# Reordering the seven Winograd products of the fast gate pairs, with the accumulator tiles, Silu hand-offs, operand-sum order and sign extraction that follow them

A Trainium2 kernel in raw Bass, reviewed for correctness before it was run.

## The reference

~~~python
import numpy as np
import jax
import jax.numpy as jnp
def _softmax(x, axis=-1):
    return jax.nn.softmax(x, axis=axis)
def _gelu(x):
    return jax.nn.gelu(x, approximate=True)
def _silu(x):
    return jax.nn.silu(x)
def _sigmoid(x):
    return jax.nn.sigmoid(x)
def _layernorm(x, axis=-1, eps=1e-05):
    m = jnp.mean(x, axis=axis, keepdims=True)
    v = jnp.var(x, axis=axis, keepdims=True)
    return (x - m) / jnp.sqrt(v + eps)
def _scatter_add(tgt, idx, src, axis=0):
    return tgt.at[idx].add(src)
def _segment_sum(src, seg, n):
    return jax.ops.segment_sum(src, seg, n)
kernel_name = 'mk_prb_d1_jaxref_r4_38bd3c'
def setup_inputs(seed: int=0):
    np.random.seed(seed)
    _w = jnp.asarray
    def _L0_attn_setup():
        import jax, jax.numpy as jnp
        import numpy as np
        K_FACTOR = 0.5
        key = jax.random.key(seed)
        k1, k2, k3, k4 = jax.random.split(key, 4)
        B, S, H, I = (1, 512, 1024, 2752)
        x = jax.random.normal(k1, (B, S, H), dtype=jnp.float32)
        w_gate = jax.random.normal(k2, (I, H), dtype=jnp.float32) * 0.02
        w_up = jax.random.normal(k3, (I, H), dtype=jnp.float32) * 0.02
        w_down = jax.random.normal(k4, (H, I), dtype=jnp.float32) * 0.02
        return {'x': x, 'w_gate': w_gate, 'w_up': w_up, 'w_down': w_down}
    _L0_attn_in = _L0_attn_setup()
    def _L0_ffn_setup():
        import jax, jax.numpy as jnp
        import numpy as np
        HID, INT, LAT, NE, K = (1024, 2048, 512, 8, 2)
        LN_EPS = 1e-05
        def _layernorm(x, gamma, beta):
            mu = jnp.mean(x, axis=-1, keepdims=True)
            var = jnp.var(x, axis=-1, keepdims=True)
            return (x - mu) * jax.lax.rsqrt(var + LN_EPS) * gamma + beta
        key = jax.random.key(seed)
        ks = jax.random.split(key, 8)
        s = lambda d: 1.0 / np.sqrt(d)
        return {'hidden_states': jax.random.normal(ks[0], (4, 512, HID), jnp.float32), 'gate_w': jax.random.normal(ks[1], (HID, NE), jnp.float32) * s(HID), 'up_w': jax.random.normal(ks[2], (HID, INT), jnp.float32) * s(HID), 'down_w': jax.random.normal(ks[3], (INT, HID), jnp.float32) * s(INT), 'fc1_w': jax.random.normal(ks[4], (HID, LAT), jnp.float32) * s(HID), 'fc2_w': jax.random.normal(ks[5], (LAT, HID), jnp.float32) * s(LAT), 'expert_w': jax.random.normal(ks[6], (LAT, LAT), jnp.float32), 'ln_gamma': jnp.ones((HID,), jnp.float32), 'ln_beta': jnp.zeros((HID,), jnp.float32)}
    _L0_ffn_in = _L0_ffn_setup()
    _d = {'L0_attn_x': _L0_attn_in['x'], 'L0_attn_w_gate': _L0_attn_in['w_gate'], 'L0_attn_w_up': _L0_attn_in['w_up'], 'L0_attn_w_down': _L0_attn_in['w_down'], 'L0_ffn_gate_w': _L0_ffn_in['gate_w'], 'L0_ffn_up_w': _L0_ffn_in['up_w'], 'L0_ffn_down_w': _L0_ffn_in['down_w'], 'L0_ffn_fc1_w': _L0_ffn_in['fc1_w'], 'L0_ffn_fc2_w': _L0_ffn_in['fc2_w'], 'L0_ffn_expert_w': _L0_ffn_in['expert_w'], 'L0_ffn_ln_gamma': _L0_ffn_in['ln_gamma'], 'L0_ffn_ln_beta': _L0_ffn_in['ln_beta']}
    _x0 = _d['L0_attn_x']
    _d['L0_attn_x'] = jax.random.normal(jax.random.fold_in(jax.random.key(seed), 1), (4, 512, 1024), dtype=_x0.dtype)
    del _x0
    return _d
def reference(L0_attn_x, L0_attn_w_gate, L0_attn_w_up, L0_attn_w_down, L0_ffn_gate_w, L0_ffn_up_w, L0_ffn_down_w, L0_ffn_fc1_w, L0_ffn_fc2_w, L0_ffn_expert_w, L0_ffn_ln_gamma, L0_ffn_ln_beta):
    def _L0_attn_ref(x, w_gate, w_up, w_down):
        import jax, jax.numpy as jnp
        import numpy as np
        K_FACTOR = 0.5
        s = jax.nn.silu(jnp.einsum('bsh,ih->bsi', x, w_gate))
        B, S, I = s.shape
        k = int(K_FACTOR * I)
        _, idx = jax.lax.top_k(-jnp.abs(s), k)
        flat = s.reshape(B * S, I)
        rows = jnp.arange(B * S)[:, None]
        flat = flat.at[rows, idx.reshape(B * S, k)].set(0.0)
        s = flat.reshape(B, S, I)
        s = s * jnp.einsum('bsh,ih->bsi', x, w_up)
        return jnp.einsum('bsi,hi->bsh', s, w_down)
    def _L0_ffn_ref(hidden_states, gate_w, up_w, down_w, fc1_w, fc2_w, expert_w, ln_gamma, ln_beta):
        import jax, jax.numpy as jnp
        import numpy as np
        HID, INT, LAT, NE, K = (1024, 2048, 512, 8, 2)
        LN_EPS = 1e-05
        def _layernorm(x, gamma, beta):
            mu = jnp.mean(x, axis=-1, keepdims=True)
            var = jnp.var(x, axis=-1, keepdims=True)
            return (x - mu) * jax.lax.rsqrt(var + LN_EPS) * gamma + beta
        logits = jnp.einsum('bsh,he->bse', hidden_states, gate_w)
        routing_weights, selected_experts = jax.lax.top_k(logits, K)
        h = jax.nn.relu(jnp.einsum('bsh,hi->bsi', hidden_states, up_w)) ** 2
        shared_out = jnp.einsum('bsi,ih->bsh', h, down_w)
        x_latent = jnp.einsum('bsh,hl->bsl', hidden_states, fc1_w)
        expert_out = jnp.einsum('bsl,lm->bsm', x_latent, expert_w)
        moe_out = expert_out * jnp.sum(routing_weights, axis=-1, keepdims=True)
        routed_out = jnp.einsum('bsl,lh->bsh', moe_out, fc2_w)
        return _layernorm(shared_out + routed_out, ln_gamma, ln_beta)
    x = L0_attn_x
    xn = _layernorm(x, axis=-1)
    x = x + _L0_attn_ref(xn, L0_attn_w_gate, L0_attn_w_up, L0_attn_w_down) + _L0_ffn_ref(xn, L0_ffn_gate_w, L0_ffn_up_w, L0_ffn_down_w, L0_ffn_fc1_w, L0_ffn_fc2_w, L0_ffn_expert_w, L0_ffn_ln_gamma, L0_ffn_ln_beta)
    return x
_drawn_inputs = setup_inputs
def setup_inputs(seed=0):
    import zlib
    import numpy as np
    out = dict(_drawn_inputs(seed))
    spreads = {'L0_ffn_ln_gamma': (1.0, 0.2), 'L0_ffn_ln_beta': (0.0, 0.1)}
    factors = {}
    for name, (base, spread) in spreads.items():
        noise = np.random.default_rng([zlib.crc32(name.encode()), seed]).standard_normal(out[name].shape)
        drawn = base * np.exp(spread * noise) if base else spread * noise
        out[name] = jnp.asarray(drawn.astype(out[name].dtype))
    for name, factor in factors.items():
        out[name] = (out[name] * factor).astype(out[name].dtype)
    return out
~~~

## The kernel before

This version passed the check below.

Parts that the change does not touch are left out, as marked.

~~~python
from collections import namedtuple
from contextlib import ExitStack
import numpy as np
import concourse.bass as bass
from concourse import mybir
F32 = mybir.dt.float32
F32R = mybir.dt.float32r
I32 = mybir.dt.int32
U8 = mybir.dt.uint8
BF16 = mybir.dt.bfloat16
I16 = mybir.dt.int16
ALU = mybir.AluOpType
ACT = mybir.ActivationFunctionType
AX = mybir.AxisListType
P = 128
N = 512
TOKENS, HID = 2048, 1024
GATED, SHARED, LATENT, EXPERTS = 2752, 2048, 512, 8
KEPT = GATED - GATED // 2
EPS = 1e-5
TILES = N // P
BLOCKS = TOKENS // N
HK = HID // P
HALF = HK // 2
LK = LATENT // P
GK = -(-GATED // P)
LAST = GATED - (GK - 1) * P
PAD = P - LAST
assert PAD == LAST
GC = -(-GATED // N)
TAIL = GATED - (GC - 1) * N
SC = SHARED // N
RING = 6
EXTRA = 4
RAW = 4
LAG = 4
BITS = 31
FAST = 2
PRODUCTS = ["A11 B11", "S2 T2", "A12 B21", "S3 T3", "S1 T1", "A22 T4", "S4 B22"]
PRODUCT_BANK = [[0, 2, 4, 6, 0, 2, 4], [6, 0, 2, 0, 2, 4, 6]]
FAST_LAG = 6
VECTOR_LO = "S1 T1"
Granule = namedtuple("Granule", "step k key tiles opens closes source")
_rest = [(("gate", c), HK) for c in range(2 * FAST, GC)]
_rest += [(("latent", 0), HK), (("hidden", 0), HK), (("hidden", 1), HK),
          (("routed", 0), LK), (("routed", 1), LK), (("shared", 0), HK), (("shared", 1), HK),
          (("hidden", 2), HK), (("hidden", 3), HK), (("up", GC - 2), HK), (("shared", 2), HK), (("shared", 3), HK)]
_rest += [(("up", c), HK) for c in range(GC - 2)]
_rest += [(("out", 0), GK), (("out", 1), GK)]
SET = {("gate", c): c % 2 for c in range(2 * FAST)}
SET.update({name: s % 2 for s, (name, n) in enumerate(_rest)})
GROUPS = [GC - 2, GC - 1, *range(GC - 2)]
CHUNKS = [c for g in GROUPS for c in range(4 * g, min(4 * g + 4, GK))]
def _first_pair(p):
    found = []
    for n in range(4 * HALF):
        c, k = 2 * p + n % 4 // 2, n // 4 + n % 2 * HALF
        found.append(Granule(("pair", p), n, ("gate", c), range(TILES), k == 0, n // 4 == HALF - 1 and n % 2 == 1,
                             (("gate", c), k)))
    return found
def _fast_pair(p):
    found = []
    for q, product in enumerate(PRODUCTS):
        right = product.split()[1]
        for k in range(HALF):
            if right[0] == "T":
                source = ("mixed", p, k, int(right[1]) - 1)
            else:
                source = (("gate", 2 * p + int(right[2]) - 1), k + HALF * (int(right[1]) - 1))
            found.append(Granule(("fast", p), HALF * q + k, ("fast", p, q), range(2), k == 0, k == HALF - 1, source))
    return found
class Plan:
    def __init__(self, later):
        self.later = later
        found = [g for p in range(FAST) for g in (_fast_pair(p) if later else _first_pair(p))]
        for name, n in _rest:
            found += [Granule(name, k, name, range(TILES), k == 0, k == n - 1, (name, k)) for k in range(n)]
        self.granules = found
        self.count = len(found)
        self.start, self.end = {}, {}
        for m, g in enumerate(found):
            self.start.setdefault(g.key, m)
            if g.closes:
                self.end[g.key] = m
# ... lines 85 to 104 left out
        if later:
            self.fast_at = {end[("fast", p, q)] + FAST_LAG: (p, q) for p in range(FAST) for q in range(len(PRODUCTS))}
            self.signs_at = {end[("fast", p, q)] + FAST_LAG + 3: (p, q) for p in range(FAST) for q in (5, 6)}
TURN_AFTER = [5, 9, 13, 17]
AHEAD = 4
TURN_LEAD = 5
PLANS = [Plan(b > 0) for b in range(BLOCKS)]
FIRST_PLAN = PLANS[0]
STREAM = [(b, m) for b in range(BLOCKS) for m in range(PLANS[b].count)]
AT = {bm: g for g, bm in enumerate(STREAM)}
FIRST = [("token", 0), ("token", 1), ("weights", 0), ("token", 2), ("token", 3), ("weights", 1)]
# ... lines 116 to 119 left out
FIRST_FILLS = _m
FIRST_USES = [2, 2, 2, 2, 2, 2, 2, 2]
# ... lines 122 to 139 left out
FILLED, USE, USED = {}, {}, []
# ... lines 141 to 166 left out
HIGH_FROM = {"latent": 0, "hidden": LK, "turn": LK + SC * TILES, "token": LK + SC * TILES + GK}
HIGHS = LK + SC * TILES + GK + 2 * TILES
def highs(b, kind, n):
    return 2 * TILES + b * HIGHS + HIGH_FROM[kind] + n
NV = TILES // 2
NS = TILES - NV
VECTOR_TILES, SCALAR_TILES = range(NV), range(NV, TILES)
SQUARE_LAG = 2
GPSIMD_HI = list(range(FIRST_PLAN.search_from, FIRST_PLAN.out0))
def scalar_his(m):
    return sum(1 for x in range(m + 1) if x not in GPSIMD_HI)
SLOT, BEFORE, LOADS = [], [], []
_last, _loads, _next = {}, [0] * (RING + EXTRA), 0
for _g, (_b, _m) in enumerate(STREAM):
    _fast = PLANS[_b].granules[_m].step[0] == "fast"
    if _fast and _m == 0:
        _order = [(_next + i) % RING for i in range(RING)] + list(range(RING, RING + EXTRA))
        _last.update({_s: _g - 1 for _s in range(RING, RING + EXTRA)})
    if _fast:
        _s = _order[_m % (RING + EXTRA)]
    else:
        _s = _next
    if _s < RING:
        _next = (_s + 1) % RING
    SLOT.append(_s)
    BEFORE.append(_last.get(_s))
    _last[_s] = _g
    _loads[_s] += _b > 0
    LOADS.append(_loads[_s])
SOURCE_AT = {_g.source: _m for _m, _g in enumerate(FIRST_PLAN.granules)}
LOADED_AGAIN = {_g.source for _g in PLANS[-1].granules}
STORES, RAW_SLOT, RAW_BEFORE, RAW_LOADS = [], [], [], []
_stores, _last, _raws = [0] * RING, {}, [0] * (2 * RAW)
for _m, _g in enumerate(FIRST_PLAN.granules):
    _stores[SLOT[_m]] += _g.source in LOADED_AGAIN
    STORES.append(_stores[SLOT[_m]])
    _s = _m % (2 * RAW) if _g.step[0] == "pair" else _m % RAW
    RAW_SLOT.append(_s)
    RAW_BEFORE.append(_last.get(_s))
    _last[_s] = _m
    _raws[_s] += 1
    RAW_LOADS.append(_raws[_s])
MIXES = FAST * HALF
MIXED, POOL_LO, VECTOR_LOS = [], [], []
_pool, _vector = 0, 0
for _b, _m in STREAM:
    _g = PLANS[_b].granules[_m]
    if _g.source[0] == "mixed":
        if PRODUCTS[_g.key[2]] == VECTOR_LO:
            _vector += 1
        else:
            _pool += 1
    MIXED.append(_pool + _vector)
    POOL_LO.append(_pool)
    VECTOR_LOS.append(_vector)
SUM_ORDER = [(1, 0), (1, 1), (2, 0), (2, 1), (3, 0), (3, 1), (4, 0), (4, 1)]
SUMS_HI_AT = {8: 3, 10: 4}
SUMS_LO_AT = {8: 3, 16: 4}
def sum_count(b, i, j):
    return len(SUM_ORDER) * (b - 1) + SUM_ORDER.index((i, j)) + 1
MAG_STEPS = (GC - 1) + 4
def searched(k):
    return 1 + k * (2 + NV)
SEARCHES = searched(BITS) + TILES + 4
def program(nc, x, w_gate, w_up, w_down, up_w, down_w, fc1_w, expert_w, fc2_w, gamma, beta, routed_w, y):
    ctx = ExitStack()
    with ctx:
        def sb(name, shape, dt):
            return ctx.enter_context(nc.sbuf_tensor(name, shape, dt))
        def over(name, shape, dt, offset):
            return nc.alloc_sbuf_tensor_at(name, shape, dt, offset=offset)
        def sem(name):
            return ctx.enter_context(nc.semaphore(name))
        split_w = nc.dram_tensor("split_w", (FIRST_PLAN.count, P, 2, N), F32, kind="Internal").ap()
        mixed_w = nc.dram_tensor("mixed_w", (MIXES, 4, P, N), F32, kind="Internal").ap()
        size = GK * TILES * P * 4
        acc_at = -(-nc.sbuf_base // 32) * 32
        a_at = acc_at + TILES * HID * 4
        u_at = a_at + size
        rows_at = u_at + size
        raw_at = rows_at + 2 * HID * 4
        signs_at = raw_at + RAW * N * 4
        sb("regions", [P, (signs_at + GK * TILES * P - acc_at) // 4], F32)
        acc = over("acc", [P, TILES, HID], F32, acc_at)
        rows = over("rows", [P, 2, HID], F32, rows_at)
        mag = over("mag", [P, GK, TILES, P], F32, a_at)
        prod = over("prod", [P, GK, TILES, P], F32, u_at)
        prod_t = [over("prod_t0", [P, GK, N], F32R, a_at), over("prod_t1", [P, GK, N], F32R, u_at)]
        hidden = [over(f"hidden{i}", [P, HK, N], F32R, u_at + i * HK * N * 4) for i in range(2)]
        squares = over("squares", [P, HK, N], F32, u_at + HK * N * 4)
        latent = [over("latent0", [P, LK, N], F32R, u_at + 2 * HK * N * 4), over("latent1", [P, LK, N], F32R, rows_at)]
        assert 2 * HK * N + LK * N <= (GK - 2) * TILES * P
        expert_raw = over("expert_raw", [P, LK, N], F32, a_at)
        fc2_raw = over("fc2_raw", [P, LK, HID], F32, a_at + LK * N * 4)
        expert = [over(f"expert{i}", [P, LK, N], F32R, a_at + (3 + i) * LK * N * 4) for i in range(2)]
        fc2 = [over(f"fc2_{i}", [P, LK, HID], F32R, u_at + i * LK * HID * 4) for i in range(2)]
        tok = [sb(f"tok{i}", [P, HK, N], F32R) for i in range(2)]
        raw = over("raw", [P, RAW, N], F32, raw_at)
        positive = over("positive", [P, GK, TILES, P], U8, signs_at)
        w = sb("w", [P, RING, 2, N], F32R)
# ... lines 267 to 300 left out
        banks = [ctx.enter_context(nc.psum_tensor(f"bank{i}", [P, N], F32)) for i in range(8)]
# ... lines 302 to 312 left out
        sums_lo = sem("sums_lo")
        fast_silu = sem("fast_silu")
        rows_loaded = [sem(f"rows_loaded{i}") for i in range(2)]
        consts_loaded = sem("consts_loaded")
# ... lines 317 to 482 left out
        def _(pool):
# ... lines 484 to 504 left out
            for b in range(BLOCKS):
                plan = PLANS[b]
                for m in range(plan.count):
                    g = AT[b, m]
                    if b == 0:
                        width = width_of(plan.granules[m])
                        words, hi, lo = raw_of(m)[:, 0:width], slot_of(g)[:, 0, 0:width], slot_of(g)[:, 1, 0:width]
                        if m in GPSIMD_HI:
                            raw_here(pool, m)
                            slot_free(pool, g)
                            pool.tensor_scalar(hi, words, 1.0, 1.0, ALU.mult, ALU.mult).then_inc(gpsimd_hi, 1)
                            pool.wait_ge(gpsimd_hi, GPSIMD_HI.index(m) + 1)
                        else:
                            pool.wait_ge(hi_ready, scalar_his(m))
                        pool.tensor_tensor(lo, words, hi, ALU.subtract).then_inc(lo_ready, 1)
                    elif POOL_LO[g] > POOL_LO[g - 1]:
                        pool.wait_ge(mixed_hi, MIXED[g])
                        pool.tensor_tensor(slot_of(g)[:, 1, :], slot_of(g)[:, 1, :].bitcast(F32), slot_of(g)[:, 0, :],
                                           ALU.subtract).then_inc(pool_lo, 1)
                    if b and m in SUMS_LO_AT:
                        for j in range(2):
                            sum_lo(b, SUMS_LO_AT[m], j)
                    if m - SQUARE_LAG in plan.hidden_at:
                        i, t = plan.hidden_at[m - SQUARE_LAG]
# ... lines 529 to 547 left out
        def _(act):
            def split(m):
                width = width_of(FIRST_PLAN.granules[m])
                raw_here(act, m)
                slot_free(act, m)
                act.activation(slot_of(m)[:, 0, 0:width], raw_of(m)[:, 0:width], ACT.Copy).then_inc(hi_ready, 1)
            def standard(e, t):
                act.wait_ge(norm_step, 5 * e + 5)
                act.activation(std[:, t:t + 1], var[:, t:t + 1], ACT.Sqrt).then_inc(std_ready, 1)
            def count(b, k, n, t):
                act.wait_ge(search, b * SEARCHES + searched(k))
                if k or n:
                    act.wait_ge(counted, (b * BITS + k) * NS + n)
                act.activation(junk_s[:, :, :], mag[:, :, t, :], ACT.Sign, scale=-1.0,
                               bias=cand[:, t:t + 1], accum_out=cnt[:, t:t + 1]).then_inc(counted, 1)
            def turn_tokens(t, fills, b):
                for h in range(2):
                    bank = banks[2 * (t % 2) + h][:, :].rearrange("p (k n) -> p k n", n=P)
                    act.wait_ge(bank_filled, fills[h])
                    if b and t < 2:
                        act.activation((a11, a12)[h][t][:, :, :], bank, ACT.Copy).then_inc(copied, 1)
                    if b and t >= 2 and h == 1:
                        if t == 3:
                            act.wait_ge(summed, 8 * (b - 1) + 1)
                        act.activation(a22[:, :, :], bank, ACT.Copy).then_inc(copied, 1)
                    act.activation(tok[0][:, h * HALF:(h + 1) * HALF, t * P:(t + 1) * P], bank,
                                   ACT.Copy).then_inc(operand_hi, 1)
            def sum_hi(b, i, j):
                columns = slice(j * P, (j + 1) * P)
                act.wait_ge(summed, 8 * (b - 1) + 4 * j + i)
                if i > 2:
                    act.wait_ge(bank_filled, filled(b - 1, ("out", 1, TILES - 1)))
                whole = sums_raw[i][:, :, columns] if i < 3 else {3: a11, 4: a12}[i][j][:, :, :]
                act.activation(sums[i][0][:, :, columns], whole, ACT.Copy).then_inc(sums_hi, 1)
            def read_fast(b, p, q):
                c, d = 2 * p, 2 * p + 1
                for j in range(2):
                    key = ("fast", p, q, j)
                    bank, value = emptied(b, key)
                    if q == 0:
                        act.wait_ge(bank_filled, filled(b, key))
                        act.activation(mag[:, 4 * c:4 * c + 4, j, :],
                                       banks[bank][:, :].rearrange("p (k n) -> p k n", n=P),
                                       ACT.Copy).then_inc(bank_emptied[bank], 1)
                    if q in (2, 4, 5, 6):
                        chunk, t = {2: (c, j), 4: (d, 2 + j), 5: (c, 2 + j), 6: (d, j)}[q]
                        words = mag[:, 4 * chunk:4 * chunk + 4, t, :]
                        act.wait_ge(bank_emptied[bank], value)
                        act.activation(words, words, ACT.Silu).then_inc(fast_silu, 1)
            def read_step(b, name):
                kind, i = name
                if kind == "routed" and i == 0:
                    act.wait_ge(stored, 16 * (b * 2 * TILES + 1))
                    act.wait_ge(route_ready, (b + 1) * (TILES + 1))
                for t in range(TILES):
                    bank = bank_of((*name, t))
                    if kind == "gate":
                        act.wait_ge(bank_filled, filled(b, (*name, t)))
                        if i < GC - 1:
                            act.activation(mag[:, 4 * i:4 * i + 4, t, :],
                                           banks[bank][:, :].rearrange("p (k n) -> p k n", n=P),
                                           ACT.Silu).then_inc(bank_emptied[bank], 1)
                        else:
                            act.activation(mag[:, GK - 2, t, :], banks[bank][:, 0:P], ACT.Silu).then_inc(silu_done, 1)
                            act.activation(mag[:, GK - 1, t, 0:LAST], banks[bank][:, P:P + LAST],
                                           ACT.Silu).then_inc(silu_done, 1)
                    if kind == "latent":
                        act.wait_ge(bank_filled, filled(b, (*name, t)))
                        act.activation(latent[0][:, t, :], banks[bank][:, :], ACT.Copy).then_inc(operand_hi, 1)
                    if kind == "hidden":
                        if b == 0 and i == 0 and t == 0:
                            for n in range(2):
                                act.wait_ge(mixes_stored[n], 16 * (MIXES // 2))
                        act.wait_ge(bank_filled, filled(b, (*name, t)))
                        act.activation(squares[:, i % 2 * TILES + t, :], banks[bank][:, :],
                                       ACT.Relu).then_inc(bank_emptied[bank], 1)
                    if kind == "routed":
                        act.wait_ge(bank_filled, filled(b, (*name, t)))
                        act.activation(acc[:, t, i * N:(i + 1) * N], banks[bank][:, :], ACT.Copy,
                                       scale=route[:, t:t + 1]).then_inc(bank_emptied[bank], 1)
            def square_hidden(b, i, t):
                bank, value = emptied(b, ("hidden", i, t))
                n = i % 2 * TILES + t
                act.wait_ge(bank_emptied[bank], value)
                act.activation(hidden[0][:, n, :], squares[:, n, :], ACT.Square).then_inc(operand_hi, 1)
            act.sem_inc(stored, 16)
            def first_parts(k):
                act.wait_ge(first_loaded[k], 32)
# ... lines 636 to 651 left out
            for b in range(BLOCKS):
                plan = PLANS[b]
                for m in range(plan.count):
# ... lines 655 to 657 left out
                    if plan.granules[m].source[0] == "mixed":
                        act.wait_ge(slot_loaded[SLOT[g]], 16 * LOADS[g])
                        act.activation(slot_of(g)[:, 0, :], slot_of(g)[:, 1, :].bitcast(F32),
                                       ACT.Copy).then_inc(mixed_hi, 1)
                    if b and m in SUMS_HI_AT:
                        for j in range(2):
                            sum_hi(b, SUMS_HI_AT[m], j)
                    if b and m in plan.fast_at:
                        read_fast(b, *plan.fast_at[m])
# ... lines 667 to 692 left out
        def _(pe):
# ... lines 694 to 713 left out
            def weights_here(b, m):
# ... lines 715 to 718 left out
                elif granule.source[0] != "mixed":
                    pe.wait_ge(slot_loaded[SLOT[g]], 16 * LOADS[g])
                elif PRODUCTS[granule.key[2]] == VECTOR_LO:
                    pe.wait_ge(vector_lo, VECTOR_LOS[g])
                else:
                    pe.wait_ge(pool_lo, POOL_LO[g])
            def fast_granule(b, m):
                granule = PLANS[b].granules[m]
                _, p, q = granule.key
                k = granule.k % HALF
                left = PRODUCTS[q].split()[0]
                weights_here(b, m)
                if granule.opens and left[0] == "S":
# ... lines 732 to 829 left out
        def _(dve):
            def moments(e, t, src):
# ... lines 832 to 836 left out
                dve.wait_ge(norm_step, 5 * e + 4)
                dve.tensor_scalar(var[:, t:t + 1], mv[:, t, 1:2], EPS, None, ALU.add).then_inc(norm_step, 1)
            def inverse(e, t):
                dve.wait_ge(std_ready, e + 1)
# ... lines 841 to 854 left out
                    dve.wait_ge(operand_hi, highs + h + 1)
                    if b and t < 2:
                        dve.wait_ge(copied, 6 * (b - 1) + 2 * t + h + 1)
                    dve.tensor_tensor(tok[1][:, h * HALF:(h + 1) * HALF, s],
                                      banks[bank][:, :].rearrange("p (k n) -> p k n", n=P),
                                      tok[0][:, h * HALF:(h + 1) * HALF, s], ALU.subtract).then_inc(bank_emptied[bank], 1)
            def sum_tokens(j, highs, b):
                a21 = banks[2 * j][:, :].rearrange("p (k n) -> p k n", n=P)
                columns = slice(j * P, (j + 1) * P)
                s1, s2 = (sums_raw[i][:, :, columns] for i in (1, 2))
                at = 8 * (b - 1) + 4 * j
                if b == 1:
                    dve.wait_ge(lo_ready, FIRST_PLAN.count)
                dve.wait_ge(operand_hi, highs + 2)
                dve.wait_ge(copied, 6 * (b - 1) + 4 + j + 1)
                dve.tensor_tensor(s1, a21, a22[:, :, :], ALU.add).then_inc(summed, 1)
                dve.wait_ge(summed, at + 1)
                dve.tensor_tensor(s2, s1, a11[j][:, :, :], ALU.subtract).then_inc(summed, 1)
                dve.wait_ge(summed, at + 2)
                dve.tensor_tensor(a11[j][:, :, :], a11[j][:, :, :], a21, ALU.subtract).then_inc(summed, 1)
                dve.tensor_tensor(a12[j][:, :, :], a12[j][:, :, :], s2, ALU.subtract).then_inc(summed, 1)
            def mix(n):
                b11, b21, b12, b22 = (raw_of(4 * n + i)[:, :] for i in range(4))
                t1, t2, t3, t4 = (mixes[n % 2][:, i, :] for i in range(4))
                for i in range(4):
                    raw_here(dve, 4 * n + i)
                if n >= 2:
                    dve.wait_ge(mixes_stored[n % 2], 16 * (n // 2))
                dve.tensor_tensor(t1, b12, b11, ALU.subtract).then_inc(mixes_made, 1)
                dve.tensor_tensor(t3, b22, b12, ALU.subtract).then_inc(mixes_made, 1)
                dve.wait_ge(mixes_made, 4 * n + 1)
                dve.tensor_tensor(t2, b22, t1, ALU.subtract).then_inc(mixes_made, 1)
                dve.wait_ge(mixes_made, 4 * n + 3)
                dve.tensor_tensor(t4, b21, t2, ALU.subtract).then_inc(mixes_made, 1)
            def read_fast(b, p, q):
                c, d = 2 * p, 2 * p + 1
                for j in range(2):
                    key = ("fast", p, q, j)
                    bank, value = emptied(b, key)
                    words = banks[bank][:, :].rearrange("p (k n) -> p k n", n=P)
                    c11, c21 = mag[:, 4 * c:4 * c + 4, j, :], mag[:, 4 * c:4 * c + 4, 2 + j, :]
                    c12, c22 = mag[:, 4 * d:4 * d + 4, j, :], mag[:, 4 * d:4 * d + 4, 2 + j, :]
                    out, term, made_by = {1: (c12, c11, 0), 2: (c11, c11, 1), 3: (c21, c12, 1), 4: (c12, c12, 3),
                                          5: (c21, c21, 4), 6: (c12, c12, 4)}[q]
                    dve.wait_ge(bank_filled, filled(b, key))
                    other, other_value = emptied(b, ("fast", p, made_by, j))
                    dve.wait_ge(bank_emptied[other], other_value)
                    if q == 4:
                        dve.tensor_tensor(c22, words, c21, ALU.add)
                    dve.tensor_tensor(out, words, term, ALU.add).then_inc(bank_emptied[bank], 1)
            def read_gate(b, c):
                if c < GC - 1:
                    if b and c < 2 * FAST:
                        p = c // 2
                        dve.wait_ge(fast_silu, (b - 1) * 8 * FAST + 8 * p + (8 if c % 2 else 6))
                        dve.wait_ge(sums_lo, sum_count(b, *SUM_ORDER[-1]))
                    else:
                        for t in range(TILES):
                            bank, value = emptied(b, ("gate", c, t))
                            dve.wait_ge(bank_emptied[bank], value)
                    parts = [(slice(4 * c, 4 * c + 4), slice(0, P))]
                else:
                    dve.wait_ge(silu_done, (b + 1) * 2 * TILES)
                    parts = [(GK - 2, slice(0, P)), (GK - 1, slice(0, LAST))]
                for i, (ks, ns) in enumerate(parts):
                    dve.tensor_scalar(positive[:, ks, :, ns], mag[:, ks, :, ns], 0.0, 2.0, ALU.is_ge,
                                      ALU.mult).then_inc(signs_done, 1)
                    dve.wait_ge(signs_done, b * (GC + 1) + c + i + 1)
                    bits = mag[:, ks, :, ns].bitcast(I32)
                    dve.tensor_scalar(bits, bits, 0x7FFFFFFF, None, ALU.bitwise_and).then_inc(mag_ready, 1)
            def read_logits(b):
                for t in range(TILES):
                    bank = bank_of(("gate", GC - 1, t))
                    dve.max(top[:, t, :], banks[bank][:, TAIL:TAIL + EXPERTS]).then_inc(route_ready, 1)
                dve.wait_ge(route_ready, b * (TILES + 1) + TILES)
                dve.tensor_tensor(route[:, :], top[:, :, 0], top[:, :, 1], ALU.add).then_inc(route_ready, 1)
            def read_step(b, name):
                kind, i = name
                if kind == "gate":
                    read_gate(b, i)
                    if i == GC - 1:
                        read_logits(b)
                        dve.memset(mag[:, GK - 1, :, LAST:P], -1.0).then_inc(mag_ready, 1)
                        dve.memset(prod[:, GK - 1, :, LAST:P], 0.0).then_inc(mag_ready, 1)
                        for t in range(TILES):
                            bank = bank_of(("gate", GC - 1, t))
                            for ks, ns, first in ((GK - 2, slice(0, P), TAIL + EXPERTS),
                                                  (GK - 1, slice(0, LAST), TAIL + EXPERTS + P)):
                                ins = dve.scalar_tensor_tensor(
                                    out=prod[:, ks, t, ns], in0=positive[:, ks, t, ns], scalar=-1.0,
                                    in1=banks[bank][:, first:first + ns.stop], op0=ALU.add, op1=ALU.mult)
                                ins.then_inc(bank_emptied[bank] if ks == GK - 1 else kept, 1)
                for t in range(TILES):
                    key = (*name, t)
                    bank, value = emptied(b, key)
                    cols = slice(i % 2 * N, (i % 2 + 1) * N)
                    if kind == "latent":
# ... lines 952 to 954 left out
                    if kind == "shared":
# ... lines 956 to 958 left out
                        dve.tensor_tensor(acc[:, t, cols], banks[bank][:, :], acc[:, t, cols],
                                          ALU.add).then_inc(bank_emptied[bank], 1)
                    if kind == "up":
                        dve.wait_ge(bank_filled, filled(b, key))
                        dve.scalar_tensor_tensor(out=prod[:, 4 * i:4 * i + 4, t, :],
                                                 in0=positive[:, 4 * i:4 * i + 4, t, :], scalar=-1.0,
                                                 in1=banks[bank][:, :].rearrange("p (k n) -> p k n", n=P),
                                                 op0=ALU.add, op1=ALU.mult).then_inc(bank_emptied[bank], 1)
            def settle(b, k):
                at = b * SEARCHES + searched(k) + NV
# ... lines 969 to 977 left out
            def search_bit(b, k):
                at = b * SEARCHES + searched(k)
                for i, t in enumerate(VECTOR_TILES):
                    dve.wait_ge(search, at + i)
                    dve.tensor_scalar(junk_v[:, :, :], mag[:, :, t, :], cand[:, t:t + 1], float(1 - (GATED - KEPT)),
                                      ALU.is_lt, ALU.add, accum_out=cnt[:, t:t + 1]).then_inc(search, 1)
            def drop_ties(b):
                at = b * SEARCHES + searched(BITS)
                for t in range(TILES):
                    dve.wait_ge(search, at + t)
                    dve.tensor_scalar(junk_v[:, :, :], mag[:, :, t, :], thr[:, t:t + 1], None, ALU.is_ge, ALU.add,
                                      accum_out=cnt[:, t:t + 1]).then_inc(search, 1)
                dve.wait_ge(search, at + TILES)
                dve.tensor_scalar(extra[:, :], cnt[:, :], -float(KEPT), None, ALU.add).then_inc(search, 1)
                dve.wait_ge(search, at + TILES + 1)
                dve.tensor_reduce(most[:, 0:1], extra[:, :], AX.X, ALU.max).then_inc(search, 1)
# ... lines 994 to 999 left out
                with dve.If(excess > 0):
                    dve.scalar_tensor_tensor(out=cand[:, :], in0=thr[:, :], scalar=0.7 * 2.0 ** -23, in1=thr[:, :],
                                             op0=ALU.mult, op1=ALU.add)
                    for t in range(TILES):
                        dve.drain()
                        dve.tensor_scalar(junk_v[:, :, :], mag[:, :, t, :], cand[:, t:t + 1], None, ALU.is_ge,
                                          ALU.add, accum_out=cnt[:, t:t + 1])
                    dve.drain()
                    dve.tensor_scalar(taken[:, :], cnt[:, :], float(KEPT), None, ALU.is_ge)
                    dve.tensor_scalar(neg[:, :], cnt[:, :], -float(KEPT), None, ALU.add)
                    dve.drain()
                    dve.copy_predicated(thr[:, :], taken[:, :], cand[:, :])
# ... lines 1012 to 1016 left out
                    for t in range(TILES):
                        dve.drain()
                        dve.tensor_scalar(junk_s[:, :, :], mag[:, :, t, :], thr[:, t:t + 1], None, ALU.is_equal)
                        dve.drain()
                        dve.tensor_tensor_scan(rank, equal, equal, 0.0, ALU.add, ALU.max)
                        dve.drain()
                        dve.scalar_tensor_tensor(out=equal, in0=rank, scalar=extra[:, t:t + 1], in1=equal,
                                                 op0=ALU.is_le, op1=ALU.mult)
                        dve.drain()
                        dve.scalar_tensor_tensor(out=mag[:, :, t, :], in0=junk_s[:, :, :], scalar=neg[:, t:t + 1],
                                                 in1=mag[:, :, t, :], op0=ALU.mult, op1=ALU.add)
                    dve.drain()
            def mask(b, g):
# ... lines 1030 to 1038 left out
            def add_out(b, i):
                for t in range(TILES):
# ... lines 1041 to 1043 left out
                    dve.tensor_tensor(acc[:, t, i * N:(i + 1) * N], banks[bank][:, :], acc[:, t, i * N:(i + 1) * N],
                                      ALU.add).then_inc(bank_emptied[bank], 1)
            def apply_norm(b, t):
                at = (b * TILES + t) * 4
                dve.tensor_scalar(acc[:, t, :], acc[:, t, :], mv[:, t, 0:1], rstd[:, t:t + 1], ALU.subtract,
                                  ALU.mult).then_inc(apply_step, 1)
                dve.wait_ge(apply_step, at + 1)
                dve.tensor_tensor(acc[:, t, :], acc[:, t, :], gamma_all[:, :], ALU.mult).then_inc(apply_step, 1)
            def apply_rest(b, t):
                at = (b * TILES + t) * 4
                dve.wait_ge(apply_step, at + 2)
                dve.tensor_tensor(acc[:, t, :], acc[:, t, :], beta_all[:, :], ALU.add).then_inc(apply_step, 1)
                dve.wait_ge(apply_step, at + 3)
                dve.wait_ge(rows_loaded[t % 2], 16 * (2 + 4 * b + t // 2 + 1))
                dve.tensor_tensor(acc[:, t, :], acc[:, t, :], rows_of(t), ALU.add).then_inc(apply_step, 1)
            def first_copy(h):
                for t in range(LK):
                    dve.wait_ge(bank_filled, FIRST_AT[("weights", h)] + t + 1)
                    dve.tensor_copy(acc[:, t, h * N:(h + 1) * N], banks[4 + t][:, :]).then_inc(bank_emptied[4 + t], 1)
            dve.sem_inc(norm_step, 1)
            dve.sem_inc(hidden_lo, 1)
            dve.memset(most[:, :], 0.0).then_inc(constants_set, 1)
            dve.wait_ge(constants_set, 1)
            normalise(0, 0, 1)
            normalise(1, 1, 1)
            turn_tokens(0, 0, 0)
            turn_tokens(1, 2, 0)
            normalise(2, 2, 2)
            normalise(3, 3, 2)
            first_copy(0)
            turn_tokens(2, 4, 0)
            turn_tokens(3, 6, 0)
            first_copy(1)
            dve.wait_ge(consts_loaded, 32)
            for b in range(BLOCKS):
                plan = PLANS[b]
                for m in range(plan.count):
                    g = AT[b, m]
                    if b == 0 and m % 4 == 0 and m // 4 < MIXES:
                        mix(m // 4)
                    if VECTOR_LOS[g] > (VECTOR_LOS[g - 1] if g else 0):
                        dve.wait_ge(mixed_hi, MIXED[g])
                        dve.tensor_tensor(slot_of(g)[:, 1, :], slot_of(g)[:, 1, :].bitcast(F32), slot_of(g)[:, 0, :],
                                          ALU.subtract).then_inc(vector_lo, 1)
                    if b and m in plan.fast_at and plan.fast_at[m][1]:
                        read_fast(b, *plan.fast_at[m])
                    if b and m in plan.signs_at:
                        p, q = plan.signs_at[m]
                        read_gate(b, 2 * p + q - 5)
                    if m in plan.read_at:
                        read_step(b, plan.read_at[m])
                    if m - SQUARE_LAG - 1 in plan.hidden_at:
                        i, t = plan.hidden_at[m - SQUARE_LAG - 1]
                        n = i % 2 * TILES + t
                        dve.wait_ge(squared, b * SC * TILES + i * TILES + t + 1)
                        dve.tensor_tensor(hidden[1][:, n, :], squares[:, n, :], hidden[0][:, n, :],
                                          ALU.subtract).then_inc(hidden_lo, 1)
                    if m in plan.read_up_at:
                        read_step(b, plan.read_up_at[m])
                    if m == plan.search_from:
                        dve.wait_ge(mag_ready, (b + 1) * MAG_STEPS)
                        dve.memset(cand[:, :].bitcast(I32), 1 << (BITS - 1)).then_inc(search, 1)
                    if m in plan.search_at:
                        if plan.search_at[m]:
                            settle(b, plan.search_at[m] - 1)
                        search_bit(b, plan.search_at[m])
                    if m == plan.search_end:
                        settle(b, BITS - 1)
                        drop_ties(b)
                    if m in plan.mask_at:
                        mask(b, plan.mask_at[m])
                    for t in range(TILES):
                        if m == plan.norm_at[t]:
                            for i in (2, 3):
                                bank, value = emptied(b, ("shared", i, t))
                                dve.wait_ge(bank_emptied[bank], value)
                            moments(TILES + 8 * b + t, t, acc[:, t, :])
                        if m == plan.norm_at[t] + 1:
                            inverse(TILES + 8 * b + t, t)
                            apply_norm(b, t)
                        if m == plan.norm_at[t] + 2:
                            apply_rest(b, t)
                        if m == plan.tokens_at[t] and b + 1 < BLOCKS:
                            normalise(TILES + 8 * b + TILES + t, t, 2 + 4 * b + 2 + t // 2 + 1)
                    if m in plan.turn_tokens_at and b + 1 < BLOCKS:
                        t = plan.turn_tokens_at[m]
                        turn_tokens(t, highs(b, "token", 2 * t), b + 1)
                    if m in plan.turned_at:
                        i = plan.turned_at[m]
                        c, bank = CHUNKS[i], bank_of(("turn", i))
                        lo, n = (prod_t[1], slice(0, P)) if c < GK - 1 else (prod_t[0], slice(LAST, P))
# ... lines 1135 to 1140 left out
def kernel(**inputs):
# ... lines 1142 to 1155 left out
    args = [nc.dram_tensor(f"{k}_dram", v.shape, F32, kind="ExternalInput").ap() for k, v in arrays.items()]
    y = nc.dram_tensor("y_dram", (TOKENS, HID), F32, kind="ExternalOutput").ap()
    routed_w = nc.dram_tensor("routed_w", (LATENT, HID), F32, kind="Internal").ap()
# ... lines 1159 to 1162 left out
~~~

## The change

From the second block on, each fast pair of gate chunks is computed with seven half-size products. The change issues them as A11·B11, S2·T2, A12·B21, S1·T1, S4·B22, S3·T3, A22·T4, so that C12 and C22 finish before C21. U2 now builds up in C21's place and U4 in C22's. The split of S4 moves ahead of that of S3, the Vector engine takes the low part of T4 instead of T1, and chunk 2p+1 has its signs extracted before chunk 2p.

~~~diff
--- before.py
+++ after.py
@@ -35,12 +35,12 @@
 RAW = 4
 LAG = 4
 BITS = 31
 FAST = 2
-PRODUCTS = ["A11 B11", "S2 T2", "A12 B21", "S3 T3", "S1 T1", "A22 T4", "S4 B22"]
+PRODUCTS = ["A11 B11", "S2 T2", "A12 B21", "S1 T1", "S4 B22", "S3 T3", "A22 T4"]
 PRODUCT_BANK = [[0, 2, 4, 6, 0, 2, 4], [6, 0, 2, 0, 2, 4, 6]]
 FAST_LAG = 6
-VECTOR_LO = "S1 T1"
+VECTOR_LO = "A22 T4"
 Granule = namedtuple("Granule", "step k key tiles opens closes source")
 _rest = [(("gate", c), HK) for c in range(2 * FAST, GC)]
 _rest += [(("latent", 0), HK), (("hidden", 0), HK), (("hidden", 1), HK),
           (("routed", 0), LK), (("routed", 1), LK), (("shared", 0), HK), (("shared", 1), HK),
@@ -218,11 +218,11 @@
             _pool += 1
     MIXED.append(_pool + _vector)
     POOL_LO.append(_pool)
     VECTOR_LOS.append(_vector)
-SUM_ORDER = [(1, 0), (1, 1), (2, 0), (2, 1), (3, 0), (3, 1), (4, 0), (4, 1)]
-SUMS_HI_AT = {8: 3, 10: 4}
-SUMS_LO_AT = {8: 3, 16: 4}
+SUM_ORDER = [(1, 0), (1, 1), (2, 0), (2, 1), (4, 0), (4, 1), (3, 0), (3, 1)]
+SUMS_HI_AT = {8: 4, 10: 3}
+SUMS_LO_AT = {8: 4, 16: 3}
 def sum_count(b, i, j):
     return len(SUM_ORDER) * (b - 1) + SUM_ORDER.index((i, j)) + 1
 MAG_STEPS = (GC - 1) + 4
 def searched(k):
@@ -589,9 +589,9 @@
                         act.activation(mag[:, 4 * c:4 * c + 4, j, :],
                                        banks[bank][:, :].rearrange("p (k n) -> p k n", n=P),
                                        ACT.Copy).then_inc(bank_emptied[bank], 1)
                     if q in (2, 4, 5, 6):
-                        chunk, t = {2: (c, j), 4: (d, 2 + j), 5: (c, 2 + j), 6: (d, j)}[q]
+                        chunk, t = {2: (c, j), 4: (d, j), 5: (d, 2 + j), 6: (c, 2 + j)}[q]
                         words = mag[:, 4 * chunk:4 * chunk + 4, t, :]
                         act.wait_ge(bank_emptied[bank], value)
                         act.activation(words, words, ACT.Silu).then_inc(fast_silu, 1)
             def read_step(b, name):
@@ -893,21 +893,21 @@
                     bank, value = emptied(b, key)
                     words = banks[bank][:, :].rearrange("p (k n) -> p k n", n=P)
                     c11, c21 = mag[:, 4 * c:4 * c + 4, j, :], mag[:, 4 * c:4 * c + 4, 2 + j, :]
                     c12, c22 = mag[:, 4 * d:4 * d + 4, j, :], mag[:, 4 * d:4 * d + 4, 2 + j, :]
-                    out, term, made_by = {1: (c12, c11, 0), 2: (c11, c11, 1), 3: (c21, c12, 1), 4: (c12, c12, 3),
-                                          5: (c21, c21, 4), 6: (c12, c12, 4)}[q]
+                    out, term, made_by = {1: (c21, c11, 0), 2: (c11, c11, 1), 3: (c22, c21, 1), 4: (c12, c22, 3),
+                                          5: (c21, c21, 3), 6: (c21, c21, 5)}[q]
                     dve.wait_ge(bank_filled, filled(b, key))
                     other, other_value = emptied(b, ("fast", p, made_by, j))
                     dve.wait_ge(bank_emptied[other], other_value)
-                    if q == 4:
-                        dve.tensor_tensor(c22, words, c21, ALU.add)
+                    if q == 5:
+                        dve.tensor_tensor(c22, words, c22, ALU.add)
                     dve.tensor_tensor(out, words, term, ALU.add).then_inc(bank_emptied[bank], 1)
             def read_gate(b, c):
                 if c < GC - 1:
                     if b and c < 2 * FAST:
                         p = c // 2
-                        dve.wait_ge(fast_silu, (b - 1) * 8 * FAST + 8 * p + (8 if c % 2 else 6))
+                        dve.wait_ge(fast_silu, (b - 1) * 8 * FAST + 8 * p + (6 if c % 2 else 8))
                         dve.wait_ge(sums_lo, sum_count(b, *SUM_ORDER[-1]))
                     else:
                         for t in range(TILES):
                             bank, value = emptied(b, ("gate", c, t))
@@ -1088,9 +1088,9 @@
                     if b and m in plan.fast_at and plan.fast_at[m][1]:
                         read_fast(b, *plan.fast_at[m])
                     if b and m in plan.signs_at:
                         p, q = plan.signs_at[m]
-                        read_gate(b, 2 * p + q - 5)
+                        read_gate(b, 2 * p + 6 - q)
                     if m in plan.read_at:
                         read_step(b, plan.read_at[m])
                     if m - SQUARE_LAG - 1 in plan.hidden_at:
                         i, t = plan.hidden_at[m - SQUARE_LAG - 1]
~~~

## The check

The check is the build for the chip, then a run in the instruction-level simulator with its race detector on. The run must end, and the outputs must be finite and agree with the reference within bounds. The ways it can end:

A. it passes
B. a data race: two accesses to the same memory (SBUF, PSUM or DRAM) that nothing orders, a PSUM bank conflict among them
C. a semaphore race: a wait that different increments can meet, or an increment or clear that is not ordered with a wait and can change what the wait sees
D. deadlock or hang: instructions wait on each other for ever, whether the build finds the cycle, the simulator stops, or the run times out
E. NaN or inf turns up in an output or on the way
F. wrong values: finite, but they differ from the reference by more than the check allows
G. a read of memory that was never written or still holds another tile's data, or an access out of bounds
H. the build refuses the kernel: no space, an operand or instruction that the hardware rules do not allow, or a check of the builder such as low-precision accumulation
I. the chip stops the program with an error

## The review, before the run

**Algebra of `read_fast`.** `mix` makes T4 = B21 − T2, so A22·T4 is added.
- q0: c11 = P(A11B11).
- q1: c21 = U2.
- q2: c11 = C11.
- q3: c22 = U2 + S1T1 = U4.
- q4: c12 = U4 + S4B22 = C12.
- q5: c22 = U4 + S3T3 = C22, and c21 = U3.
- q6: c21 = U3 + A22T4 = C21.

All four results are right. The Silu table `{2: (c, j), 4: (d, j), 5: (d, 2 + j), 6: (c, 2 + j)}` touches each quadrant once it is final.

**Same-engine ordering in `read_fast`.** q3 waits for q1, q4 for q3, q5 for q3 and q6 for q5.
- The doubtful case is q4 reading c22 and q5 overwriting it, because q5 names only q3.
- In pair 0, DVE reads q4 at m=25 (19+6) and q5 at m=29.
- At m=25 ACT waits for q4's `bank_emptied` before its Silu, and only then does its m=26 copy that increments `mixed_hi`.
- DVE waits for that `mixed_hi` at m=26, because T4 (m=24..27) is now `VECTOR_LO`. The overwrite is therefore ordered through ACT. Pair 1 works the same way, 28 granules later.
- At q5 the c22 write carries no increment, but the c21 write behind it on DVE does. The old q4 used this pattern.

**Banks.** `PRODUCT_BANK` and `FAST_LAG` are unchanged. Each reader empties the same bank at the same m, so PE's waits resolve as before.

**Operand sums.** S4 is split at m=8 and used at m=16. S3's low part is made at m=16 and used at m=20. `sum_count` follows the new `SUM_ORDER`, and `sum_hi`'s waits on `summed` (4 and 8, then 3 and 7) are satisfiable. The buffer layout behind `sums` is not shown, so a small doubt remains there.

**Mixed weights.** `MIXED`, `POOL_LO` and `VECTOR_LOS` are derived from `PRODUCTS` and `VECTOR_LO`, so PE's waits match. ACT makes its copy for m before any wait in `read_fast` at that m, so ACT and DVE do not block each other.

**`fast_silu`.** Each pair adds 2 at q2, q4, q5 and q6. The odd chunk needs 6 and the even chunk 8, which matches `(6 if c % 2 else 8)`.

**Sign extraction: the least trusted place.** `signs_at` fires for q5 at m=23+9=32 and for q6 at m=27+9=36. `read_gate(b, 2 * p + 6 - q)` therefore runs c=1 first and c=0 second. Inside `read_gate` the unchanged wait is:

`dve.wait_ge(signs_done, b * (GC + 1) + c + i + 1)`

This uses the chunk number c as the count of earlier increments, which holds only if chunks come in the order 0, 1, 2, …

GC = 6, so a block contributes (GC−1)+2 = 7 increments. Block 0 leaves `signs_done` at 7.

At b=1, m=32, c=1:
- `fast_silu` ≥ 6 and `sums_lo` ≥ 8 can both be met.
- The `positive` instruction raises `signs_done` to 8.
- DVE then waits for 7+1+0+1 = 9.

The ninth increment comes from c=0 at m=36, on the same DVE queue, behind this wait. No other visible line increments `signs_done`. Another source would also have defeated the wait's purpose in the old version, which is to order the read of `mag` before the in-place `bitwise_and`. The old order gave 8 for c=0 and 9 for c=1, so it was satisfiable.

DVE therefore stops for ever. PE, ACT and Pool run on until they need a bank emptied or a value from DVE. This is the unsatisfiable semaphore wait that the Trainium skill's "Debugging Trainium Hangs" lists first among causes. The m=32 point comes before any output of block 1, so wrong values never get a chance to appear.

**Other classes.** Shapes, dtypes and allocations are unchanged. No new read of unwritten memory appears, since each quadrant is written before it is used as a term.

Chances: A 3%, B 4%, C 1%, D 89%, E 0.5%, F 1%, G 1%, H 0.3%, I 0.2%.
Forecast: D.

## The result

The version deadlocked.

~~~text
DeadlockException: Deadlock detected!
simulate(): machine quiescent with 54 timeline(s) still parked — deadlock:
  core 0 I-19679: parked on SemWait { wait: SyncWait { sync_type: semaphore, id: 154, ant_name: Some("signs_done"), wait_mode: sem_ge_imm, wait_value: Some(9), wait_reg: None }, receive_overhead_ns: 7 }
  core 0 I-19681: parked on DeviceAcquire { device: Engine { engine: DVE, component: WAIT_STAGE }, role: OTHER, parts: DeviceParts { mask: 65535, mode: 0 } }
  core 0 I-3478: parked on SemWait { wait: SyncWait { sync_type: semaphore, id: 127, ant_name: Some("mixed_hi"), wait_mode: sem_ge_imm, wait_value: Some(19), wait_reg: None }, receive_overhead_ns: 35 }
  core 0 I-3480: parked on DeviceAcquire { device: Engine { engine: Pool, component: WAIT_STAGE }, role: OTHER, parts: DeviceParts { mask: 65535, mode: 0 } }
  core 0 I-3482: parked on DeviceAcquire { device: Engine { engine: Pool, component: WAIT_STAGE }, role: OTHER, parts: DeviceParts { mask: 65535, mode: 0 } }
  core 0 I-3484: parked on DeviceAcquire { device: Engine { engine: Pool, component: WAIT_STAGE }, role: OTHER, parts: DeviceParts { mask: 65535, mode: 0 } }
  core 0 I-3486: parked on DeviceAcquire { device: Engine { engine: Pool, component: WAIT_STAGE }, role: OTHER, parts: DeviceParts { mask: 65535, mode: 0 } }
  core 0 I-3488: parked on DeviceAcquire { device: Engine { engine: Pool, component: WAIT_STAGE }, role: OTHER, parts: DeviceParts { mask: 65535, mode: 0 } }
  core 0 I-3490: parked on DeviceAcquire { device: Engine { engine: Pool, component: WAIT_STAGE }, role: OTHER, parts: DeviceParts { mask: 65535, mode: 0 } }
  core 0 I-3492: parked on DeviceAcquire { device: Engine { engine: Pool, component: WAIT_STAGE }, role: OTHER, parts: DeviceParts { mask: 65535, mode: 0 } }
  core 0 I-3494: parked on DeviceAcquire { device: Engine { engine: Pool, component: WAIT_STAGE }, role: OTHER, parts: DeviceParts { mask: 65535, mode: 0 } }
  core 0 I-3502: parked on DeviceAcquire { device: Engine { engine: Pool, component: ISSUE_QUEUE }, role: OTHER, parts: DeviceParts { mask: 65535, mode: 0 } }
  core 0 I-4763: parked on SemWait { wait: SyncWait { sync_type: semaphore, id: 147, ant_name: Some("bank_emptied4"), wait_mode: sem_ge_imm, wait_value: Some(22), wait_reg: None }, receive_overhead_ns: 8 }
  core 0 I-4765: parked on DeviceAcquire { device: Engine { engine: Activation, component: WAIT_STAGE }, role: OTHER, parts: DeviceParts { mask: 65535, mode: 0 } }
  core 0 I-4767: parked on DeviceAcquire { device: Engine
~~~

## The repair

A later version passed the same check. Against the failing version:

~~~diff
--- before.py
+++ after.py
@@ -913,19 +913,19 @@
                             bank, value = emptied(b, ("gate", c, t))
                             dve.wait_ge(bank_emptied[bank], value)
                     parts = [(slice(4 * c, 4 * c + 4), slice(0, P))]
                 else:
                     dve.wait_ge(silu_done, (b + 1) * 2 * TILES)
                     parts = [(GK - 2, slice(0, P)), (GK - 1, slice(0, LAST))]
                 for i, (ks, ns) in enumerate(parts):
                     dve.tensor_scalar(positive[:, ks, :, ns], mag[:, ks, :, ns], 0.0, 2.0, ALU.is_ge,
                                       ALU.mult).then_inc(signs_done, 1)
-                    dve.wait_ge(signs_done, b * (GC + 1) + c + i + 1)
+                    dve.wait_ge(signs_done, b * (GC + 1) + (c ^ 1 if b and c < 2 * FAST else c) + i + 1)
                     bits = mag[:, ks, :, ns].bitcast(I32)
                     dve.tensor_scalar(bits, bits, 0x7FFFFFFF, None, ALU.bitwise_and).then_inc(mag_ready, 1)
             def read_logits(b):
                 for t in range(TILES):
                     bank = bank_of(("gate", GC - 1, t))
                     dve.max(top[:, t, :], banks[bank][:, TAIL:TAIL + EXPERTS]).then_inc(route_ready, 1)
                 dve.wait_ge(route_ready, b * (TILES + 1) + TILES)
                 dve.tensor_tensor(route[:, :], top[:, :, 0], top[:, :, 1], ALU.add).then_inc(route_ready, 1)
             def read_step(b, name):
~~~

## Why

**The fault.** The change swaps the order in which the two chunks of a fast pair reach `read_gate`. It leaves in place a wait whose value assumes that the chunk number equals the number of chunks already done. The swap is made by `read_gate(b, 2 * p + 6 - q)`. Because `signs_at` still fires for q = 5 before q = 6, chunk 2p + 1 now comes first. The wait that was not adapted is `dve.wait_ge(signs_done, b * (GC + 1) + c + i + 1)`.

**The arithmetic.** GC is 6. Block 0 raises `signs_done` once for each of chunks 0 to 4 and twice for chunk 5, which gives 7 and equals GC + 1. In block 1, product 5 of pair 0 ends at granule 23, so `signs_at` fires at 23 + 6 + 3 = 32 and calls `read_gate(1, 1)`. Its `positive` instruction raises the count to 8. The next line waits for 7 + 1 + 0 + 1 = 9.

The ninth increment belongs to chunk 0. Product 6 ends at granule 27, so chunk 0 is read at granule 36. That is later in code order on the same Vector queue. The engine waits for its own later instruction, and no other line shown raises `signs_done`.

The tool reports `signs_done` parked with `wait_value: Some(9)`. By the formula, 9 arises only for c = 1 in block 1: block 0 stops at 7, and the other waits of block 1 are 8 and 10 to 14. In the old order, chunk 0 waited for 8 and chunk 1 for 9, each after its own increment.

**The other parked engines in the printed part of the log follow from this one.**
- At granule 33 the Scalar engine enters `read_fast` for product 6 of pair 0, whose `PRODUCT_BANK` entry is 4. It waits for `bank_emptied4`, which the Vector engine raises in its own `read_fast` at granule 33, after the stuck wait in code order. The lines that give the value 22 are left out.
- Pair 0 has 16 mixed granules, and pair 1's first ones are granules 32, 33 and 34, so the 19th mixed copy belongs to granule 34. The Scalar engine would make that copy after granule 33. The Pool engine is parked on `mixed_hi` at 19.

**The repair.** One expression changes: `(c ^ 1 if b and c < 2 * FAST else c)` replaces `c`. In block 1, chunk 1 now waits for 8, chunk 0 for 9, chunk 3 for 10 and chunk 2 for 11. Chunks 4 and 5 keep 12, 13 and 14. Block 0 still takes its chunks in order, and `b` being zero keeps its values.

This cures the fault. Each wait again equals the count reached by the `positive` instruction just before it, so the read of `mag` is still ordered ahead of the in-place `bitwise_and`. Deleting the wait would have removed that ordering.

The other edits are not part of the fault. The new `PRODUCTS`, `VECTOR_LO`, `SUM_ORDER`, `read_fast` terms, Silu table and `fast_silu` thresholds all remain in the later version, which passed the same check.

**Not settled.** The log does not print the value of `signs_done`; 8 is inferred by counting. The printed list of parked instructions is cut off, so the rest of the 54 timelines is not accounted for.

## On a chip

It would very probably hang on a chip too (not run): the wait needs an increment that stands behind it in the Vector engine's own in-order queue. This rests on the code and on the Trainium skill's "Debugging Trainium Hangs", which lists unsatisfiable semaphore waits among the causes of a kernel that never returns.

## The review in hindsight

The review was right, in letter and in cause. The deciding step was to ask what the unchanged wait means under the new call order: "This uses the chunk number c as the count of earlier increments, which holds only if chunks come in the order 0, 1, 2, …". It then put numbers on both sides: 8 increments made, 9 demanded, the ninth behind the wait at granule 36. The tool printed that same semaphore and that same value. Checking the old order against the formula (8, then 9) showed why the earlier version could meet this wait.

One detail is loose. "PE, ACT and Pool run on until they need a bank emptied or a value from DVE" fits the Scalar engine, parked on `bank_emptied4`. The Pool engine was parked on `mixed_hi`, which the Scalar engine raises; it stalls one step removed.

The doubt it left open, the `sums` buffers, is answered for this check by the repaired version, which keeps those lines and passed with the race detector on. The same pass agrees with its argument that the overwrite of c22 in product 5 is ordered.

## What to carry to other kernels

When a change reorders calls, look for every wait whose value is computed from an item's index. Where the value takes the index as the count of earlier increments, it is correct only where the index still equals that count, so recompute it as the number of increments up to and including the one the wait is meant to see. Also read the unchanged helpers that the reordered calls enter: here the adapted thresholds on `fast_silu` stood in the same function as the `signs_done` wait that was not adapted. On a semaphore that one engine alone raises, that engine's own wait must not exceed the count that its earlier instructions bring the semaphore to.
